# A change to a kernel

A Trainium2 kernel in Tile. Each change is traced through the code before it is run; then its result is given, and at the end why.

## The inputs

The reference program's inputs, by name, type and shape:

~~~text
L0_attn_hidden_states: float32 [2, 512, 512]
L0_attn_Wq: float32 [512, 4096]
L0_attn_bq: float32 [4096]
L0_attn_Wk: float32 [512, 4096]
L0_attn_bk: float32 [4096]
L0_attn_Wv: float32 [512, 4096]
L0_attn_bv: float32 [4096]
L0_attn_Wo: float32 [4096, 512]
L0_attn_bo: float32 [512]
L0_attn_gq: float32 [4096]
L0_attn_gk: float32 [4096]
L0_ffn_W_base: float32 [512, 512]
L0_ffn_b_base: float32 [512]
L0_ffn_W_gate: float32 [8, 512]
L0_ffn_W_thr: float32 [1, 512]
L0_ffn_b_thr: float32 [1]
L0_ffn_A: float32 [8, 16, 512]
L0_ffn_B: float32 [8, 512, 16]
~~~

## The kernel

This version passes the check below.

~~~python
from contextlib import ExitStack
import concourse.bass as bass
import concourse.tile as tile
from concourse import mybir
from concourse.bass import ts
from concourse.bass_isa import ReduceOp
from concourse.masks import make_identity
from concourse._compat import with_exitstack
F32 = mybir.dt.float32
AF = mybir.ActivationFunctionType
ALU = mybir.AluOpType
AX = mybir.AxisListType
P = 128
S = 512
D = 512
H = 32
INNER = H * P
NT = S // P
NK = D // P
GH = 4
E, R = 8, 16
ET = mybir.EngineType
IN_ORDER = {ET.PE, ET.DVE, ET.Activation, ET.Pool}
LN_EPS = 1e-5
RMS_EPS = 1e-6
@with_exitstack
def kernel_body(ctx: ExitStack, tc: tile.TileContext, x, wq, wk, wv, wo, vecs, rows, wbase, gates, bexp, out):
    nc = tc.nc
    B = x.shape[0]
    N = H * B
    const = ctx.enter_context(tc.tile_pool(name="const", bufs=1))
    xpool = ctx.enter_context(tc.tile_pool(name="xpool", bufs=B * NT))
    npool = ctx.enter_context(tc.tile_pool(name="npool", bufs=B * NK))
    vpool = ctx.enter_context(tc.tile_pool(name="vpool", bufs=2 * B * NT))
    qpool = ctx.enter_context(tc.tile_pool(name="qpool", bufs=5))
    kpool = ctx.enter_context(tc.tile_pool(name="kpool", bufs=5))
    opool = ctx.enter_context(tc.tile_pool(name="opool", bufs=GH * B + 10))
    spool = ctx.enter_context(tc.tile_pool(name="spool", bufs=3))
    tmp = ctx.enter_context(tc.tile_pool(name="tmp", bufs=6))
    wpool = ctx.enter_context(tc.tile_pool(name="wpool", bufs=4))
    small = ctx.enter_context(tc.tile_pool(name="small", bufs=4))
    psum = ctx.enter_context(tc.tile_pool(name="psum", bufs=4, space=bass.MemoryType.PSUM))
    dram = ctx.enter_context(tc.tile_pool(name="dram", bufs=1, space=bass.MemoryType.DRAM))
    def tt(name):
        return tmp.tile([P, 512], F32, tag="tmp", name=name)
    def wide(name):
        return spool.tile([P, NT, 512], F32, tag="wide", name=name)
    def pt(name, tag):
        return psum.tile([P, 512], F32, tag=tag, name=name)
    def load_x(b, t, name):
        xt = xpool.tile([P, D], F32, tag="x", name=f"{name}{b}_{t}")
        nc.sync.dma_start(out=xt, in_=x[b, ts(t, P), :])
        return xt
    def load_w(src, name):
        w = wpool.tile([P, 4, 512], F32, tag="w", name=name)
        nc.sync.dma_start(out=w, in_=src.rearrange("(c p) f -> p c f", p=P))
        return w
    xs = [[load_x(b, t, "x") for t in range(NT)] for b in range(B)]
    wq0 = load_w(wq[:, ts(0, GH * P)], "w_q0")
    ident = const.tile([P, P], F32, tag="ident", name="ident")
    make_identity(nc, ident)
    ones = const.tile([P, P], F32, tag="ones", name="ones")
    nc.gpsimd.memset(ones, 1.0)
    epst = const.tile([P, 3], F32, tag="epst", name="epst")
    nc.gpsimd.memset(epst[:, 0:1], LN_EPS)
    nc.gpsimd.memset(epst[:, 1:2], RMS_EPS)
    nc.gpsimd.memset(epst[:, 2:3], P * RMS_EPS)
    vec = const.tile([P, 5, H], F32, tag="vec", name="vec")
    nc.sync.dma_start(out=vec, in_=vecs)
    bq, bk, bv = (vec[:, i, :] for i in range(3))
    row = const.tile([P, 2 * D + 1], F32, tag="row", name="row")
    nc.sync.dma_start(out=row, in_=rows.partition_broadcast(P))
    bo_b, bbase_b, bthr = row[:, 0:D], row[:, D : 2 * D], row[:, 2 * D : 2 * D + 1]
    gate_sb = const.tile([P, NK, E * R + E + 1], F32, tag="gate", name="gate_sb")
    nc.sync.dma_start(out=gate_sb, in_=gates.rearrange("(c p) f -> p c f", p=P))
    bexp_sb = const.tile([P, D], F32, tag="bexp", name="bexp_sb")
    nc.sync.dma_start(out=bexp_sb, in_=bexp)
    def normed(pairs, name):
        waiting = []
        def scale():
            i, dst, src, mv, rs = waiting.pop(0)
            nc.vector.reciprocal(rs, rs)
            shift = small.tile([P, 1], F32, tag="shift", name=f"shift_{name}_{i}")
            nc.vector.scalar_tensor_tensor(shift, mv[:, 0:1], -1.0, rs, ALU.mult, ALU.mult)
            nc.scalar.activation(dst, src, AF.Identity, bias=shift, scale=rs)
            return i
        for i, (dst, src) in enumerate(pairs):
            st = small.tile([P, 6], F32, tag="st", name=f"st_{name}_{i}")
            mv = small.tile([P, 2], F32, tag="mv", name=f"mv_{name}_{i}")
            nc.vector.bn_stats(st, src)
            nc.vector.bn_aggr(mv, st)
            rs = small.tile([P, 1], F32, tag="rs", name=f"rs_{name}_{i}")
            nc.scalar.activation(rs, mv[:, 1:2], AF.Sqrt, bias=epst[:, 0:1], scale=1.0)
            waiting.append((i, dst, src, mv, rs))
            if i > 0:
                yield scale()
        yield scale()
    def norm_transposed(tiles, name, tag):
        n = wide(f"n_{name}")
        pss = [pt(f"nt_{name}_{c}", tag) for c in range(NK)]
        for i in normed([(n[:, i, :], t) for i, t in enumerate(tiles)], name):
            for c in range(NK):
                nc.tensor.transpose(pss[c][:, ts(i, P)], n[:, i, ts(c, P)], ident)
        outs = []
        for c in range(NK):
            o = npool.tile([P, 512], F32, tag="nT", name=f"nT_{name}_{c}")
            if c % 2 == 0:
                nc.vector.tensor_copy(o, pss[c])
            else:
                nc.scalar.copy(o, pss[c])
            outs.append(o)
        return outs
    def project(xTs, w_src, bias, name, pool, keep, accs, first=None):
        for g in range(H // GH):
            w = first if g == 0 and first is not None else load_w(w_src[:, ts(g, GH * P)], f"w_{name}{g}")
            turns = [(j, b) for j in range(GH) for b in range(B)]
            if first is not None and g == 0:
                turns.sort(key=lambda turn: turn[1])
            for j, b in turns:
                h = g * GH + j
                if b == len(xTs):
                    xTs.append(norm_transposed(xs[b], f"a{b}", "aux"))
                ps = pt(f"ps_{name}{b}_{h}", "ps")
                for c in range(NK):
                    nc.tensor.matmul(ps, w[:, c, ts(j, P)], xTs[b][c], start=(c == 0), stop=(c == NK - 1))
                o = pool.tile([P, 512], F32, tag=name, name=f"{name}{b}_{h}")
                nc.vector.tensor_scalar(o, ps, bias[:, h : h + 1], None, ALU.add)
                nc.sync.dma_start(out=keep[b, h], in_=o)
                if h == 0:
                    nc.scalar.activation(accs[b], o, AF.Square)
                else:
                    sq = tt(f"sq_{name}{b}_{h}")
                    nc.scalar.activation(sq, o, AF.Square)
                    nc.gpsimd.tensor_tensor(accs[b], accs[b], sq, ALU.add)
                yield h, b
    def attention():
        xTs = [norm_transposed(xs[0], "a0", "aux")]
        gqk = const.tile([P, H], F32, tag="gqk", name="gqk")
        nc.vector.tensor_tensor(gqk, vec[:, 3, :], vec[:, 4, :], ALU.mult)
        same = const.tile([P, 4, 32], F32, tag="same", name="same")
        for i in range(4):
            rows32 = slice(32 * i, 32 * i + 32)
            for j in range(4):
                nc.vector.tensor_copy(same[rows32, j, :], ident[rows32, rows32])
        rqs = [const.tile([P, 512], F32, tag=f"rq{b}", name=f"rq{b}") for b in range(B)]
        rks = [const.tile([P, NT], F32, tag=f"rk{b}", name=f"rk{b}") for b in range(B)]
        keptq = dram.tile([B, H, P, 512], F32, tag="q", name="keptq")
        keptk = dram.tile([B, H, P, 512], F32, tag="k", name="keptk")
        accq = [xpool.tile([P, 512], F32, tag="x", name=f"accq{b}") for b in range(B)]
        acck = [xpool.tile([P, 512], F32, tag="x", name=f"acck{b}") for b in range(B)]
        for _ in project(xTs, wq, bq, "q", qpool, keptq, accq, wq0):
            pass
        for turn in project(xTs, wk, bk, "k", kpool, keptk, acck):
            if turn == (1, 0):
                for b in range(B):
                    ssq = pt(f"ssq{b}", "aux")
                    nc.tensor.matmul(ssq, ones, accq[b], start=True, stop=True)
                    nc.scalar.activation(rqs[b], ssq, AF.Sqrt, bias=epst[:, 1:2], scale=1.0 / INNER)
                    nc.vector.reciprocal(rqs[b], rqs[b])
        def key_scales(b):
            ssk = pt(f"ssk{b}", "aux")
            for t in range(NT):
                nc.tensor.matmul(ssk[:, t : t + 1], acck[b][:, ts(t, P)], ones[:, 0:1], start=True, stop=True)
            nc.scalar.activation(rks[b], ssk[:, 0:NT], AF.Sqrt, bias=epst[:, 2:3], scale=float(P) / INNER)
            nc.vector.reciprocal(rks[b], rks[b])
        vs, wvs, wos = {}, {}, {}
        def load_wv(g):
            if g < H // GH:
                wvs[g] = load_w(wv[:, ts(g, GH * P)], f"wv{g}")
        def load_wo(g):
            wos[g] = load_w(wo[ts(g, GH * P), :], f"wo{g}")
        def values(g, n):
            b, t = divmod(n, NT)
            ps = pt(f"psv{b}_{g}_{t}", "aux")
            for c in range(NK):
                nc.tensor.matmul(ps, xTs[b][c][:, ts(t, P)], wvs[g][:, c, :], start=(c == 0), stop=(c == NK - 1))
            v = vpool.tile([P, 512], F32, tag="v", name=f"v{b}_{g}_{t}")
            nc.scalar.copy(v, ps)
            vs[b, g, t] = v
        qs, kk = {}, {}
        def fetch(i):
            h, b = divmod(i, B)
            k = kpool.tile([P, 512], F32, tag="k", name=f"kh{b}_{h}")
            nc.sync.dma_start(out=k, in_=keptk[b, h])
            q = qpool.tile([P, 512], F32, tag="q", name=f"qh{b}_{h}")
            nc.sync.dma_start(out=q, in_=keptq[b, h])
            qs[i], kk[i] = q, k
        def scaled(i):
            h, b = divmod(i, B)
            nc.vector.scalar_tensor_tensor(qs[i], qs[i], gqk[:, h : h + 1], rqs[b], ALU.mult, ALU.mult)
        ss, ms = {}, {}
        def scores(i):
            h, b = divmod(i, B)
            s = wide(f"s{b}_{h}")
            for k in range(NT):
                ps = pt(f"pss{b}_{h}_{k}", "ps")
                nc.tensor.matmul(ps, kk[i][:, ts(k, P)], qs[i], start=True, stop=True)
                nc.scalar.activation(s[:, k, :], ps, AF.Copy, scale=rks[b][:, k : k + 1])
            m = tt(f"m{b}_{h}")
            nc.vector.tensor_tensor(m, s[:, 0, :], s[:, 1, :], ALU.max)
            nc.vector.tensor_tensor(m, m, s[:, 2, :], ALU.max)
            nc.vector.tensor_tensor(m, m, s[:, 3, :], ALU.max)
            top = tt(f"top{b}_{h}")
            nc.gpsimd.partition_all_reduce(top, m, P, ReduceOp.max)
            ss[i], ms[i] = s, top
        def sums(i):
            s = ss[i]
            d = tt(f"d{i}")
            nc.vector.tensor_tensor(d, s[:, 0, :], s[:, 1, :], ALU.add)
            nc.vector.tensor_tensor(d, d, s[:, 2, :], ALU.add)
            nc.vector.tensor_tensor(d, d, s[:, 3, :], ALU.add)
            return d
        def turned(i, d):
            dT = tt(f"dT{i}")
            nc.vector.transpose(dT, d)
            part = small.tile([P, 16], F32, tag="part", name=f"part{i}")
            nc.vector.tensor_reduce(part, dT.rearrange("p (j r) -> p j r", r=32), AX.X, ALU.add)
            return part
        def reciprocals(i, part):
            psd = pt(f"psd{i}", "aux")
            nc.tensor.matmul(psd[:, 0:16], same.rearrange("p i c -> p (i c)"), part, start=True, stop=True)
            inv = small.tile([P, 16], F32, tag="inv", name=f"inv{i}")
            nc.vector.reciprocal(inv, psd[:, 0:16])
            r = tt(f"r{i}")
            nc.vector.transpose(
                r.rearrange("p (j c) -> p j c", c=32), inv.unsqueeze(2).to_broadcast([P, 16, 32])
            )
            return r
        def exponentials(i):
            s, top = ss[i], ms[i]
            nc.vector.tensor_tensor(s, s, top.unsqueeze(1).to_broadcast([P, NT, 512]), ALU.subtract)
            nc.scalar.activation(s, s, AF.Exp)
        os = {}
        def weighted(i):
            h, b = divmod(i, B)
            g, j = divmod(h, GH)
            po = pt(f"o{b}_{h}", "ps")
            for k in range(NT):
                nc.tensor.matmul(po, vs[b, g, k][:, ts(j, P)], ss[i][:, k, :], start=(k == 0), stop=(k == NT - 1))
            return po
        def divided(i, po, r):
            h, b = divmod(i, B)
            o = opool.tile([P, 512], F32, tag="o", name=f"oh{b}_{h}")
            nc.vector.tensor_tensor(o, po, r, ALU.mult)
            nc.scalar.activation(o, o, AF.Identity, bias=bv[:, h : h + 1], scale=1.0)
            os[b, h] = o
        ys = [xpool.tile([P, 512], F32, tag="x", name=f"y{n}") for n in range(B * NT)]
        def outward(g, n):
            b, t = divmod(n, NT)
            ps = pt(f"psy{b}_{g}_{t}", "aux")
            for j in range(GH):
                o = os[b, g * GH + j]
                nc.tensor.matmul(ps, o[:, ts(t, P)], wos[g][:, j, :], start=(j == 0), stop=(j == GH - 1))
            return lambda: nc.vector.tensor_tensor(ys[n], ps, bo_b if g == 0 else ys[n], ALU.add)
        G = GH * B
        NG = H // GH
        v_tasks = {i: [] for i in range(N)}
        for k in range(NT):
            v_tasks[k // 2].append((0, NT + k))
        for k in range(G):
            v_tasks[2 + k * 6 // G].append((1, k))
        for i in range(G, N - G):
            v_tasks[i].append((i // G + 1, i % G))
        o_tasks = {i: [] for i in range(N)}
        early = G * (NG - 2) * 7 // 8
        for k in range(G * (NG - 1)):
            i = G + k * 8 // 7 if k < early else N - G + (k - early) * G // (G * (NG - 1) - early)
            o_tasks[i].append((k // G, k % G))
        load_wv(0)
        load_wv(1)
        for i in range(3):
            fetch(i)
        for i in range(2):
            scaled(i)
        for n in range(NT):
            if n >= 2:
                key_scales(n - 2)
            values(0, n)
        scores(0)
        exponentials(0)
        for i in range(N):
            g, n = divmod(i, G)
            if i + 3 < N:
                fetch(i + 3)
            if i + 2 < N:
                scaled(i + 2)
            if n == 4:
                load_wo(g)
                load_wv(g + 2)
            d = sums(i)
            if i + 1 < N:
                scores(i + 1)
            adds = [outward(*task) for task in o_tasks[i]]
            for task in v_tasks[i]:
                values(*task)
            part = turned(i, d)
            if i + 1 < N:
                exponentials(i + 1)
            for add in adds:
                add()
            po = weighted(i)
            divided(i, po, reciprocals(i, part))
        again = [[kpool.tile([P, 512], F32, tag="k", name=f"xr{b}_{t}") for t in range(NT)] for b in range(B)]
        for b in range(B):
            for t in range(NT):
                nc.sync.dma_start(out=again[b][t], in_=x[b, ts(t, P), :])
        wb = load_w(wbase, "wb")
        adds = [outward(NG - 1, n) for n in range(NT)]
        for add in adds:
            add()
        adds = [outward(NG - 1, NT + n) for n in range(NT)]
        for b in range(B):
            x2 = ys[b * NT : (b + 1) * NT]
            for _ in residual(again[b], x2, f"r{b}"):
                pass
            if b == 0:
                first = ffn(0, x2, wb)
                next(first)
                for add in adds:
                    add()
                next(first)
            else:
                second = ffn(1, x2, wb)
                next(second)
                next(first)
                next(second)
                next(second)
                for _ in first:
                    pass
                for _ in second:
                    pass
    def residual(xts, ys, name):
        for i in normed([(y, y) for y in ys], name):
            nc.vector.tensor_tensor(ys[i], ys[i], xts[i], ALU.add)
            yield i
    def ffn(b, xs, w):
        xT = norm_transposed(xs, f"f{b}", "ps" if b == 0 else "aux")
        yield
        hs = tmp.tile([P, NT, E * R + E + 1], F32, tag="hs", name=f"hs{b}", bufs=1)
        for t in range(NT):
            ps = pt(f"hg{b}_{t}", "aux")
            for c in range(NK):
                nc.tensor.matmul(
                    ps[:, 0 : E * R + E + 1], xT[c][:, ts(t, P)], gate_sb[:, c, :], start=(c == 0), stop=(c == NK - 1)
                )
            nc.scalar.copy(hs[:, t, :], ps[:, 0 : E * R + E + 1])
        pss = []
        for t in range(NT):
            ps = pt(f"f{b}_{t}", "ps")
            for c in range(NK):
                nc.tensor.matmul(ps, xT[c][:, ts(t, P)], w[:, c, :], start=(c == 0), stop=False)
            pss.append(ps)
        yield
        def sm(name, n=NT):
            return small.tile([P, n], F32, tag=name, name=f"{name}{b}", bufs=1)
        def per_token(v):
            return v.unsqueeze(2).to_broadcast([P, NT, E])
        gl = hs[:, :, E * R : E * R + E]
        mx = sm("gmx")
        nc.vector.tensor_reduce(mx, gl, AX.X, ALU.max)
        ew = small.tile([P, NT, E], F32, tag="ew", name=f"ew{b}", bufs=1)
        nc.vector.tensor_tensor(ew, gl, per_token(mx), ALU.subtract)
        nc.scalar.activation(ew, ew, AF.Exp)
        thr = sm("thr")
        nc.scalar.activation(thr, hs[:, :, E * R + E], AF.Sigmoid, bias=bthr, scale=1.0)
        nc.vector.tensor_scalar(thr, thr, 1.0 / 8.0, None, ALU.mult)
        se = sm("gse")
        nc.vector.tensor_reduce(se, ew, AX.X, ALU.add)
        nc.vector.reciprocal(se, se)
        nc.vector.tensor_tensor(ew, ew, per_token(se), ALU.mult)
        nc.vector.tensor_tensor(ew, ew, per_token(thr), ALU.subtract)
        nc.vector.tensor_scalar(ew, ew, 0.0, None, ALU.max)
        ws = sm("gws")
        nc.vector.tensor_reduce(ws, ew, AX.X, ALU.add)
        iz = sm("giz")
        nc.vector.tensor_scalar(iz, ws, 0.0, None, ALU.is_equal)
        nc.vector.tensor_tensor(ws, ws, iz, ALU.add)
        nc.vector.reciprocal(ws, ws)
        nc.vector.tensor_scalar(ws, ws, 2.0, None, ALU.mult)
        nc.vector.tensor_tensor(ew, ew, per_token(ws), ALU.mult)
        pst = pt(f"hT{b}", "aux")
        for t in range(NT):
            hw = tt(f"hw{b}_{t}")
            nc.vector.tensor_tensor(
                hw[:, 0 : E * R].rearrange("p (e r) -> p e r", r=R),
                hs[:, t, 0 : E * R].rearrange("p (e r) -> p e r", r=R),
                ew[:, t, :].unsqueeze(2).to_broadcast([P, E, R]),
                ALU.mult,
            )
            nc.tensor.transpose(pst[:, ts(t, P)], hw[:, 0:P], ident)
        hT = tt(f"hwT{b}")
        nc.scalar.copy(hT, pst)
        zs = []
        for t in range(NT):
            nc.tensor.matmul(pss[t], hT[:, ts(t, P)], bexp_sb, start=False, stop=True)
            z = vpool.tile([P, 512], F32, tag="v", name=f"z{b}_{t}")
            nc.vector.tensor_tensor(z, pss[t], bbase_b, ALU.add)
            zs.append(z)
        yield
        for t in residual(xs, zs, f"z{b}"):
            nc.sync.dma_start(out=out[b, ts(t, P), :], in_=zs[t])
    with tc.manual_schedule(engines=IN_ORDER):
        attention()
def kernel(
    L0_attn_hidden_states, L0_attn_Wq, L0_attn_bq, L0_attn_Wk, L0_attn_bk, L0_attn_Wv, L0_attn_bv, L0_attn_Wo,
    L0_attn_bo, L0_attn_gq, L0_attn_gk, L0_ffn_W_base, L0_ffn_b_base, L0_ffn_W_gate, L0_ffn_W_thr, L0_ffn_b_thr,
    L0_ffn_A, L0_ffn_B,
):
    import numpy as np
    import concourse.bacc as bacc
    from concourse.bass_utils import run_bass_kernel_spmd
    head_vectors = [L0_attn_bq, L0_attn_bk, L0_attn_bv, L0_attn_gq, L0_attn_gk]
    arrays = {
        "x": L0_attn_hidden_states,
        "wq": L0_attn_Wq,
        "wk": L0_attn_Wk,
        "wv": L0_attn_Wv,
        "wo": L0_attn_Wo,
        "vecs": np.stack([np.asarray(v).reshape(H, P).T for v in head_vectors], axis=1),
        "rows": np.concatenate([np.asarray(v).reshape(-1) for v in (L0_attn_bo, L0_ffn_b_base, L0_ffn_b_thr)]),
        "wbase": np.asarray(L0_ffn_W_base).T,
        "gates": np.concatenate(
            [np.asarray(L0_ffn_A).reshape(E * R, D), np.asarray(L0_ffn_W_gate), np.asarray(L0_ffn_W_thr)], axis=0
        ).T,
        "bexp": np.asarray(L0_ffn_B).transpose(0, 2, 1).reshape(E * R, D),
    }
    arrays = {f"in_{k}": np.ascontiguousarray(v) for k, v in arrays.items()}
    shape = arrays["in_x"].shape
    nc = bacc.Bacc("TRN2", target_bir_lowering=False, num_devices=1)
    args = [nc.dram_tensor(k, v.shape, mybir.dt.from_np(v.dtype), kind="ExternalInput").ap() for k, v in arrays.items()]
    args.append(nc.dram_tensor("out", shape, F32, kind="ExternalOutput").ap())
    with tile.TileContext(nc) as tc:
        kernel_body(tc, *args)
    r = run_bass_kernel_spmd(nc, [arrays], core_ids=[0])
    return r.results[0]["out"]
~~~

## The check

Each version is built for the chip and then run in the instruction-level simulator with its race detector on. The run must end, and the outputs must be finite and agree with the reference within bounds. A version can fail by a data race, a semaphore race, a deadlock, NaN or inf, wrong values, a read of memory that it has not written, or a refusal by the build. The simulator fills memory that was never written with NaN and refuses most reads of bytes that still belong to an earlier tile. Tile gives a tile its slot at its first write; tiles of one tag take their slots in the order in which the code first writes them, while other ready work may be reordered; a deadlock over slots is found when the kernel is built. The race detector takes semaphore waits and drains, with what follows from them, as order. Queue order serves between TensorE's matmuls and transposes, except in the row-tile case below; on another engine it does not order a compute instruction's write after an earlier compute instruction's read, whatever the distance. It also counts as data races, when nothing orders them, two engines on one PSUM bank and 32-partition quadrant, reads included; two matmuls from different row tiles of one tiling mode into one bank and quadrant; and two Pool instructions in which different Q7 cores both read or both write the same 16 partitions, the cores being counted from each operand's start partition. A wait on an engine's compute instruction covers its earlier compute instructions. Most reads of SBUF or PSUM bytes last written under another tensor's name are refused, padding included.

## Change 1, to the kernel above

~~~diff
--- before.py
+++ after.py
@@ -45,7 +45,11 @@
         return tmp.tile([P, 512], F32, tag="tmp", name=name)
     def wide(name):
         return spool.tile([P, NT, 512], F32, tag="wide", name=name)
-    def pt(name, tag):
+    turn_of = [0]
+    def pt(name, tag=None):
+        if tag is None:
+            tag = ("ps", "aux")[turn_of[0] % 2]
+            turn_of[0] += 1
         return psum.tile([P, 512], F32, tag=tag, name=name)
     def load_x(b, t, name):
         xt = xpool.tile([P, D], F32, tag="x", name=f"{name}{b}_{t}")
@@ -71,6 +75,7 @@
     row = const.tile([P, 2 * D + 1], F32, tag="row", name="row")
     nc.sync.dma_start(out=row, in_=rows.partition_broadcast(P))
     bo_b, bbase_b, bthr = row[:, 0:D], row[:, D : 2 * D], row[:, 2 * D : 2 * D + 1]
+    nbthr = const.tile([P, 1], F32, tag="nbthr", name="nbthr")
     gate_sb = const.tile([P, NK, E * R + E + 1], F32, tag="gate", name="gate_sb")
     nc.sync.dma_start(out=gate_sb, in_=gates.rearrange("(c p) f -> p c f", p=P))
     bexp_sb = const.tile([P, D], F32, tag="bexp", name="bexp_sb")
@@ -120,7 +125,7 @@
                 h = g * GH + j
                 if b == len(xTs):
                     xTs.append(norm_transposed(xs[b], f"a{b}", "aux"))
-                ps = pt(f"ps_{name}{b}_{h}", "ps")
+                ps = pt(f"ps_{name}{b}_{h}")
                 for c in range(NK):
                     nc.tensor.matmul(ps, w[:, c, ts(j, P)], xTs[b][c], start=(c == 0), stop=(c == NK - 1))
                 o = pool.tile([P, 512], F32, tag=name, name=f"{name}{b}_{h}")
@@ -135,6 +140,7 @@
                 yield h, b
     def attention():
         xTs = [norm_transposed(xs[0], "a0", "aux")]
+        nc.vector.tensor_scalar(nbthr, bthr, -1.0, None, ALU.mult)
         gqk = const.tile([P, H], F32, tag="gqk", name="gqk")
         nc.vector.tensor_tensor(gqk, vec[:, 3, :], vec[:, 4, :], ALU.mult)
         same = const.tile([P, 4, 32], F32, tag="same", name="same")
@@ -153,12 +159,12 @@
         for turn in project(xTs, wk, bk, "k", kpool, keptk, acck):
             if turn == (1, 0):
                 for b in range(B):
-                    ssq = pt(f"ssq{b}", "aux")
+                    ssq = pt(f"ssq{b}")
                     nc.tensor.matmul(ssq, ones, accq[b], start=True, stop=True)
                     nc.scalar.activation(rqs[b], ssq, AF.Sqrt, bias=epst[:, 1:2], scale=1.0 / INNER)
                     nc.vector.reciprocal(rqs[b], rqs[b])
         def key_scales(b):
-            ssk = pt(f"ssk{b}", "aux")
+            ssk = pt(f"ssk{b}")
             for t in range(NT):
                 nc.tensor.matmul(ssk[:, t : t + 1], acck[b][:, ts(t, P)], ones[:, 0:1], start=True, stop=True)
             nc.scalar.activation(rks[b], ssk[:, 0:NT], AF.Sqrt, bias=epst[:, 2:3], scale=float(P) / INNER)
@@ -171,7 +177,7 @@
             wos[g] = load_w(wo[ts(g, GH * P), :], f"wo{g}")
         def values(g, n):
             b, t = divmod(n, NT)
-            ps = pt(f"psv{b}_{g}_{t}", "aux")
+            ps = pt(f"psv{b}_{g}_{t}")
             for c in range(NK):
                 nc.tensor.matmul(ps, xTs[b][c][:, ts(t, P)], wvs[g][:, c, :], start=(c == 0), stop=(c == NK - 1))
             v = vpool.tile([P, 512], F32, tag="v", name=f"v{b}_{g}_{t}")
@@ -193,7 +199,7 @@
             h, b = divmod(i, B)
             s = wide(f"s{b}_{h}")
             for k in range(NT):
-                ps = pt(f"pss{b}_{h}_{k}", "ps")
+                ps = pt(f"pss{b}_{h}_{k}")
                 nc.tensor.matmul(ps, kk[i][:, ts(k, P)], qs[i], start=True, stop=True)
                 nc.scalar.activation(s[:, k, :], ps, AF.Copy, scale=rks[b][:, k : k + 1])
             m = tt(f"m{b}_{h}")
@@ -217,7 +223,7 @@
             nc.vector.tensor_reduce(part, dT.rearrange("p (j r) -> p j r", r=32), AX.X, ALU.add)
             return part
         def reciprocals(i, part):
-            psd = pt(f"psd{i}", "aux")
+            psd = pt(f"psd{i}")
             nc.tensor.matmul(psd[:, 0:16], same.rearrange("p i c -> p (i c)"), part, start=True, stop=True)
             inv = small.tile([P, 16], F32, tag="inv", name=f"inv{i}")
             nc.vector.reciprocal(inv, psd[:, 0:16])
@@ -234,7 +240,7 @@
         def weighted(i):
             h, b = divmod(i, B)
             g, j = divmod(h, GH)
-            po = pt(f"o{b}_{h}", "ps")
+            po = pt(f"o{b}_{h}")
             for k in range(NT):
                 nc.tensor.matmul(po, vs[b, g, k][:, ts(j, P)], ss[i][:, k, :], start=(k == 0), stop=(k == NT - 1))
             return po
@@ -247,7 +253,7 @@
         ys = [xpool.tile([P, 512], F32, tag="x", name=f"y{n}") for n in range(B * NT)]
         def outward(g, n):
             b, t = divmod(n, NT)
-            ps = pt(f"psy{b}_{g}_{t}", "aux")
+            ps = pt(f"psy{b}_{g}_{t}")
             for j in range(GH):
                 o = os[b, g * GH + j]
                 nc.tensor.matmul(ps, o[:, ts(t, P)], wos[g][:, j, :], start=(j == 0), stop=(j == GH - 1))
@@ -311,7 +317,7 @@
         adds = [outward(NG - 1, NT + n) for n in range(NT)]
         for b in range(B):
             x2 = ys[b * NT : (b + 1) * NT]
-            for _ in residual(again[b], x2, f"r{b}"):
+            for _ in residual(again[b], x2, f"r{b}", nc.gpsimd):
                 pass
             if b == 0:
                 first = ffn(0, x2, wb)
@@ -321,17 +327,15 @@
                 next(first)
             else:
                 second = ffn(1, x2, wb)
-                next(second)
-                next(first)
-                next(second)
-                next(second)
+                for part in (second, first, first, second, second):
+                    next(part)
                 for _ in first:
                     pass
                 for _ in second:
                     pass
-    def residual(xts, ys, name):
+    def residual(xts, ys, name, engine=nc.vector):
         for i in normed([(y, y) for y in ys], name):
-            nc.vector.tensor_tensor(ys[i], ys[i], xts[i], ALU.add)
+            engine.tensor_tensor(ys[i], ys[i], xts[i], ALU.add)
             yield i
     def ffn(b, xs, w):
         xT = norm_transposed(xs, f"f{b}", "ps" if b == 0 else "aux")
@@ -362,8 +366,9 @@
         nc.vector.tensor_tensor(ew, gl, per_token(mx), ALU.subtract)
         nc.scalar.activation(ew, ew, AF.Exp)
         thr = sm("thr")
-        nc.scalar.activation(thr, hs[:, :, E * R + E], AF.Sigmoid, bias=bthr, scale=1.0)
-        nc.vector.tensor_scalar(thr, thr, 1.0 / 8.0, None, ALU.mult)
+        nc.scalar.activation(thr, hs[:, :, E * R + E], AF.Exp, bias=nbthr, scale=-1.0)
+        nc.vector.tensor_scalar(thr, thr, 8.0, 8.0, ALU.mult, ALU.add)
+        nc.vector.reciprocal(thr, thr)
         se = sm("gse")
         nc.vector.tensor_reduce(se, ew, AX.X, ALU.add)
         nc.vector.reciprocal(se, se)
@@ -390,6 +395,7 @@
             nc.tensor.transpose(pst[:, ts(t, P)], hw[:, 0:P], ident)
         hT = tt(f"hwT{b}")
         nc.scalar.copy(hT, pst)
+        yield
         zs = []
         for t in range(NT):
             nc.tensor.matmul(pss[t], hT[:, ts(t, P)], bexp_sb, start=False, stop=True)
~~~

### Trace

1. The diff, hunk by hunk.
- `pt` gets an optional tag. Untagged calls alternate between "ps" and "aux" through `turn_of`. The pool stays at 4 slots per tag, 8 banks in all.
- `nbthr` is a new const tile [P, 1], later written by `nc.vector.tensor_scalar(nbthr, bthr, -1.0, None, ALU.mult)`.
- These tiles become untagged: `ps_...` in `project`, `ssq`, `ssk`, `psv`, `pss`, `psd`, `o` and `psy`.
- The tiles `nt_...`, `hg`, `f`, `hT` keep explicit tags.
- The add of `r0` and `r1` in `residual` goes to `nc.gpsimd`.
- The tail drives the generators as `(second, first, first, second, second)`, and `ffn` gains one `yield` after `nc.scalar.copy(hT, pst)`.
- The sigmoid becomes Exp, then `*8 + 8`, then reciprocal.

2. `nbthr`: who writes it before its first read? The Vector instruction after the first `norm_transposed` writes it from `row`, which a DMA loaded. The read is `bias=nbthr` in `ffn`, far later, and Tile makes the semaphore. It adds 4 bytes per partition of data (128 at most with padding). Both operands are in SBUF and fp32. This place is sound.

3. Is the new threshold the same number? `Exp(-h - b)` gives e^-(h+b). `tensor_scalar(thr, thr, 8.0, 8.0, mult, add)` gives 8 + 8e^-(h+b), and the reciprocal gives sigmoid(h+b)/8. The old lines gave sigmoid times 1/8. The values agree.

4. Pool add in `residual`: `ys[i]`, `xts[i]` and the output are whole [128, 512] SBUF tiles. The Trainium skill (GPSIMD Engine Reference) denies this engine PSUM, and none of these tiles is in PSUM. Each instruction writes its own `ys[i]`, and core k uses its own 16 partitions for inputs and output alike. The next reader is `bn_stats` on Vector, a cross-engine dependency that Tile tracks. No race appears.

5. Slots under alternation. `manual_schedule(engines=IN_ORDER)` names PE, DVE, Activation and Pool, so each of these follows the written order. The useful count is therefore how many tiles of one tag are live in written order; above 4 there is trouble if the release sits later on an engine that is already blocked.

6. `project`: each `ps_...` is written by four matmuls and read at once by `tensor_scalar`. For g = 0 the query turns are sorted by b, so j = 0..3 with b = 0 come first (ps, aux, ps, aux). Then `norm_transposed(xs[1], "a1", "aux")` needs four aux slots. The two aux projections before it have their readers already written, so at most 4 aux are live. `ssq0`, `ssq1` and `ssk` are read right after their matmuls. This stretch fits.

7. Main loop, with B = 2, N = 64, G = 8, NG = 8. `early` = 8·6·7//8 = 42. For k < 42 there is at most one outward per i; for k = 42..55, i = 56 + (k-42)·8//14, so at most two. At i = 0 there are no `psy` tiles; `pss` ×4 are each copied at once, and two `psv` are read at once. At i = 30 one `psy` at most stays open across `values` and `exponentials` and closes in `add()`. At i = 56, k = 42 and 43 give two open `psy`, one per tag, closed before `weighted`. Then `po` and `psd` are open together, one in each tag. The largest live count per tag is about 2, well inside 4.

8. After the loop, `adds = [outward(NG - 1, n) for n in range(NT)]` makes four untagged tiles, two ps and two aux, and their adds follow directly. Then `adds = [outward(NG - 1, NT + n) for n in range(NT)]` makes four more. Four consecutive untagged calls always split two and two, whatever the parity of `turn_of`. So two ps and two aux slots hold `psy1_7_*` until the lambdas run.

9. Where do those lambdas run? With b = 0 the order is: `residual(again[0], ...)`; `first = ffn(0, x2, wb)`; `next(first)`; only then `for add in adds: add()`. No `pt` call lies in `residual`. The first `next(first)` runs `norm_transposed(xs, "f0", "ps")`, whose tag argument is still `"ps" if b == 0 else "aux"`. Does it fit into ps?

10. `pss` there is four ps tiles. For i = 0, the PE writes c = 0, 1, 2, 3: `nc.tensor.transpose(pss[c][:, ts(i, P)], ...)`. All four stay live until the copies after the loop over i. Two ps slots are held by `psy`, so c = 0 and c = 1 get slots and c = 2 needs one of the two held ones. Before the change all four `psy` sat in aux and ps was empty, hence no such need.

11. Can the held slots come free? Their only reader is `nc.vector.tensor_tensor(ys[n], ps, bo_b if g == 0 else ys[n], ALU.add)`, written after `nc.vector.tensor_copy(o, pss[c])` on the same in-order Vector queue. The copy of `pss[0]` needs the transpose for i = 3, which follows the blocked c = 2 transpose of i = 0 on the in-order PE. So PE waits on the Vector adds, Vector waits on a copy before them, and that copy waits on PE. The cycle is closed. It involves no timing, and slot order within a tag follows the code.

12. The rest of the tail, briefly. `first` passes its third yield (`hT0`, aux) after `norm_transposed(f1)` in aux, and its fourth yield releases the `f0` ps tiles before `second` opens `f1`. `hs` with one buffer is read by `first` before `second` writes it. This new order itself is consistent.

13. Weighing. Numbers, operands and the Pool add hold up. The fault is the mismatch between alternating `psy` tags and the fixed "ps" of the transposes for `f0`: 2 held + 4 wanted against 4 slots, with the releases behind the blocked work. It is met while the build allocates slots, before any simulation, on every schedule that keeps the written order. The forecast is a deadlock found at build.

Verdict before the run: it deadlocks (chance of passing: 4 in 100).

### Result

The version deadlocked.

~~~text
DeadlockException: Deadlock detected!
Tile nt_f0_2_5758 (needed by I-5778, InstMatmult from kernel.py::108) is waiting for a slot of tag 'ps' of pool 'psum' (bufs=4); all of that tag's slots are held by nt_f0_0_5756, nt_f0_1_5757, psy1_7_0_5691, psy1_7_2_5701.
If the tiles on a line above must be live at the same time, raise bufs= for their tag or give some of them another tag.
  line 438, in kernel: with tile.TileContext(nc) as tc:
~~~

## Trying a fix

Steps 10 and 11 found this fault. In the message psy1_7_0 and psy1_7_2 are the two held `ps` tiles, nt_f0_0 and nt_f0_1 fill the other slots of bufs=4, and nt_f0_2 is refused. The repair keeps the second tail batch out of `ps`.

~~~diff
--- before.py
+++ after.py
@@ -252,7 +252,7 @@
             os[b, h] = o
         ys = [xpool.tile([P, 512], F32, tag="x", name=f"y{n}") for n in range(B * NT)]
-        def outward(g, n):
+        def outward(g, n, tag=None):
             b, t = divmod(n, NT)
-            ps = pt(f"psy{b}_{g}_{t}")
+            ps = pt(f"psy{b}_{g}_{t}", tag)
             for j in range(GH):
                 o = os[b, g * GH + j]
@@ -315,5 +315,5 @@
         for add in adds:
             add()
-        adds = [outward(NG - 1, NT + n) for n in range(NT)]
+        adds = [outward(NG - 1, NT + n, "aux") for n in range(NT)]
         for b in range(B):
             x2 = ys[b * NT : (b + 1) * NT]
~~~

The four held `psy` tiles fill `aux`, and the four `nt_f0` tiles have `ps` to themselves. The adds precede `hg0`, the next `aux` user, and the first batch's adds are written before the second batch. The pool stays at 8 banks and every other alternation remains. What remains is the tail that the deadlock hid: `nt_f1` in `aux`, the generator order, the Pool adds and the Exp form all look consistent on paper, so a pass is likely. Chance of passing: 92 in 100.

The patched version passed the check.

The pass confirms that pinning the second batch to `aux` removes the wait, and that nothing the deadlock had hidden fails the check; the patched version was not run on a chip. The patch cures the fault. It gives up alternation for those four `psy` tiles only. Running their `add()` loop before the first `next(first)` would be another place to mend. No run tested the other hunks alone.

## Why change 1 failed

The rule that decides the case comes from the code, the slot count and `IN_ORDER`, and the message confirms it: tiles that stay open across a call that takes a whole tag by name must leave that tag free when their readers are written after the call on an in-order engine that the call itself holds up. The passing kernel had the same late `add()`, but its four `psy` tiles all sat in "aux", leaving "ps" empty for `norm_transposed(xs, "f0", "ps")`.

On a chip. The build stops while the instructions are being ordered, so no program exists and nothing reaches a chip.

The trace in hindsight. The forecast was right and by the real cause. Steps 8 to 11 decided it. Recounted: `early` is 42, at most one `outward` per trip for k < 42 and at most two after, two `psy` per tag in each batch after the loop. The pass of the patched version shows, as far as the check goes and for all hunks together, that the Pool add, `nbthr`, the Exp threshold, the new `yield` order and the alternation in the main loop hold up. No step leaned on left-out lines.

To carry over. When tiles move from a fixed PSUM tag to an alternating one, recount every tag at each point where tiles stay open across a call that takes a whole tag by name. Check whether their readers are written after that call on an in-order engine.
